# A change to a kernel

A Trainium2 kernel in raw Bass. Each change is traced through the code before it is run; then its result is given, and at the end why.

## The inputs

From the reference program:

~~~python
kernel_name = 'mk_macaron_d1_jaxref_r2_87d737'
~~~

The reference program's inputs, by name, type and shape:

~~~text
L0_attn_x: float32 [2, 4096, 512]
L0_attn_Wq: float32 [512, 512]
L0_attn_Wk: float32 [512, 512]
L0_attn_Wv: float32 [512, 512]
L0_attn_Wo: float32 [512, 512]
L0_attn_bo: float32 [512]
L0_ffn_attn_mask: bool [2048, 2048]
L0_ffn_Wg: float32 [512, 16]
L0_ffn_Wq: float32 [16, 512, 64]
L0_ffn_bq: float32 [16, 64]
L0_ffn_Wkv: float32 [16, 512, 128]
L0_ffn_bkv: float32 [16, 128]
L0_ffn_Wo: float32 [16, 64, 512]
L0_ffn_bo: float32 [512]
L0_ffn_ln_g: float32 [512]
L0_ffn_ln_b: float32 [512]
~~~

## The kernel

This version passes the check below. Parts that the changes do not touch are left out, as marked.

~~~python
from contextlib import ExitStack
import concourse.bass as bass
from concourse import mybir
P = 128
BATCH, LEN, E = 2, 4096, 512
H, D = 16, 32
QUADS = P // D
GROUPS = E // P
C = 128
CHUNKS = LEN // C
DA = D + 1
TOK = BATCH * C
# ... lines 13 to 15 left out
SUM_DOWN = 2.0 ** -27
# ... lines 17 to 19 left out
F16 = mybir.dt.float16
# ... lines 21 to 24 left out
HI, LO = 0, 1
PASSES = ((HI, HI), (HI, LO), (LO, HI))
K_STACK = (HI, HI, LO)
Q_STACK = (HI, LO, HI)
STACK = len(K_STACK) * D
RESTACKS = QUADS * len(K_STACK)
class Signal:
    def __init__(self, sem, per, by=1, base=0):
        self.sem, self.per, self.by, self.base = sem, per, by, base
    def at(self, i, k=0):
        return i * (self.per * self.by) + (self.base + self.by * (k + 1))
def wait(eng, signal, i, k=0):
    if isinstance(i, int) and i < 0:
        return
    eng.wait_ge(signal.sem, signal.at(i, k))
def build(nc, x, Wq, Wk, Wv, Wo, attn_bo, ln_g, ln_b, out):
    with ExitStack() as ctx:
        def sb(name, shape, dt=F32):
            return ctx.enter_context(nc.sbuf_tensor(name, shape, dt))
        def ps(name, shape=(P, E), dt=F32):
            return ctx.enter_context(nc.psum_tensor(name, list(shape), dt))
        def sem(name):
            return ctx.enter_context(nc.semaphore(name))
# ... lines 48 to 56 stand in the diff
        neg_half = sb("neg_half", [P, BATCH])
        half4 = sb("half4", [P, 4])
        wT = [sb(f"wT{m}", [P, 2, GROUPS, E], F16) for m in range(4)]
# ... lines 60 to 66 left out
        inv_scale = sb("inv_scale", [P, 2])
        f_bound = sb("f_bound", [P, 2])
        f_scale = sb("f_scale", [P, 2])
# ... lines 70 to 78 stand in the diff
        raw = sb("raw", [P, BATCH, 6])
        stat0 = sb("stat0", [P, BATCH, 2])
        stat1 = sb("stat1", [P, BATCH, 2])
        stat2 = sb("stat2", [P, BATCH, 2])
        var0 = sb("var0", [P, BATCH])
        var1 = sb("var1", [P, BATCH])
        var2 = sb("var2", [P, BATCH])
        rstd0 = sb("rstd0", [P, BATCH])
        rstd1 = sb("rstd1", [P, BATCH])
        rstd2 = sb("rstd2", [P, BATCH])
        minus_one = sb("minus_one", [P, BATCH])
        neg_mean = sb("neg_mean", [P, BATCH])
# ... lines 91 to 97 stand in the diff
        KS = [sb(f"KS{p}", [P, H, TOK], F16) for p in range(2)]
        KN = [sb(f"KN{p}", [P, BATCH, 2, E], F16) for p in range(2)]
        VN = [sb(f"VN{p}", [P, BATCH, 2, H, DA], F16) for p in range(2)]
        AM = sb("AM", [P, 4, E])
        A = sb("A", [P, BATCH, 2, GROUPS, E], F16)
        wnat = [A[:, m].rearrange("p f g q -> p (f g q)").bitcast(F32).rearrange("p (c e) -> p c e", c=GROUPS)
# ... lines 104 to 110 stand in the diff
        RDEN = sb("RDEN", [P, 2, H // 2])
        ATTN = sb("ATTN", [P, BATCH, E])
        AT = sb("AT", [P, BATCH, 2, E], F16)
        X2 = sb("X2", [P, BATCH, E])
        Y = sb("Y", [P, BATCH, E])
# ... lines 116 to 125 stand in the diff
        consts_done = sem("consts_done")
        pool_step = sem("pool_step")
# ... lines 128 to 145 left out
        x1bo_done = sig("x1bo_done", 1)
        g0_done, g2_done = sig("g0_done", 2), sig("g2_done", 2)
        x_gained, x1_done, xn_done = sig("x_gained", 2), sig("x1_done", 2), sig("xn_done", 2)
        xT_filled, xT_hi, xT_lo = sig("xT_filled", 2), sig("xT_hi", 2), sig("xT_lo", 2)
        q_filled, q_exp, q_relu = sig("q_filled", 2), sig("q_exp", 2), sig("q_relu", 2)
        q_phi, q_hi, q_lo = sig("q_phi", 2), sig("q_hi", 2), sig("q_lo", 2)
# ... lines 152 to 158 stand in the diff
        sc_copied, sc_cut = sig("sc_copied", 4), sig("sc_cut", 4)
# ... lines 160 to 167 stand in the diff
        y_stored = sig("y_stored", 1, 16)
        a_lo_even = sem("a_lo_even")
        last_var, last_rstd = sem("last_var"), sem("last_rstd")
# ... lines 171 to 177 stand in the diff
                self.t, self.r = t, r
                self.number = isinstance(t, int)
            def chunk(self, ahead):
                return self.t * 2 + (self.r + ahead)
            def parity(self, ahead):
                return (self.r + ahead) % 2
            def pair(self, ahead, by):
                return self.t * by + ((self.r + ahead) // 2 + 1) * by
            def has(self, ahead):
                return not self.number or 0 <= self.chunk(ahead) < steps
# ... lines 188 to 198 left out
        def pair_wait(eng, sems, st, ahead, by):
            eng.wait_ge(sems[st.parity(ahead)], st.pair(ahead, by))
        passed = {e: sem(f"passed_{e}") for e in ("sp", "pool", "dve")}
        def stand(eng, name):
            eng.sem_inc(passed[name], 1)
        block = ctx.enter_context(nc.Block())
        @block.sync
        def _(sp):
            def load_x(i):
                sp.dma_start(X[:, i], x[:, i * C:(i + 1) * C, :].rearrange("b p e -> p b e")).then_inc(x_loaded[i], 16)
            load_x(0)
            sp.dma_start(gain[:], ln_g.rearrange("(a n) -> a n", a=1).to_broadcast([P, E])).then_inc(norm_consts_loaded, 16)
            sp.dma_start(shift[:], ln_b.rearrange("(a n) -> a n", a=1).to_broadcast([P, E])).then_inc(norm_consts_loaded, 16)
            for m in W_ORDER:
                sp.dma_start(wnat[m], weights[m].rearrange("(c p) e -> p c e", p=P)).then_inc(w_loaded[m], 16)
            sp.dma_start(obias[:], attn_bo.rearrange("(a n) -> a n", a=1).to_broadcast([P, E])).then_inc(obias_loaded, 16)
            load_x(1)
            def body(st):
                n, p = st.chunk(1), st.parity(1)
                if st.has(4) and (not st.number or st.chunk(4) >= 2):
                    wait(sp, x_gained, st.chunk(2), 1)
                    stand(sp, "sp")
                    i = st.chunk(4)
                    start = i * C
                    sp.dma_start(X[:, st.parity(4)], x[:, bass.ds(start, C), :].rearrange("b p e -> p b e")).then_inc(x_loaded[st.parity(4)], 16)
# ... lines 224 to 235 stand in the diff
                                         KT[D * h:D * h + D, half]).then_inc(k_stacked[p], 16)
                if st.has(-1):
                    i = st.chunk(-1)
                    wait(sp, y_done, i, 1)
                    stand(sp, "sp")
                    sp.dma_start(out[:, bass.ds(i * C, C), :].rearrange("b p e -> p b e"), Y[:]).then_inc(y_stored.sem, 16)
                if st.has(0) and not st.has(1):
                    i = st.chunk(0)
                    for b in range(BATCH):
                        wait(sp, y_done, i, b)
                        sp.dma_start(out[b, i * C:(i + 1) * C, :], Y[:, b]).then_inc(y_stored.sem, 16)
            run_first(body)
            run(sp, body)
            sp.wait_ge(y_stored.sem, y_stored.at(steps - 2) + 16 * BATCH)
        @block.gpsimd
        def _(pool):
            g = nc.gpsimd
            count = [0]
            def link(ins):
                count[0] += 1
                ins.then_inc(pool_step, 1)
                pool.wait_ge(pool_step, count[0])
            g.memset(neg_half[:], -0.5)
            g.memset(half4[:], 0.5)
# ... lines 260 to 275 stand in the diff
                    wait(pool, rstd_done, prev)
                wait(pool, stat_done, i, 1)
                a, c = (1.0 + EPS, EPS * EPS) if double else (1.0, EPS)
                stand(pool, "pool")
                g.tensor_scalar(var[:], stat[:, :, 1], a, c, ALU.mult, ALU.add).then_inc(var_done.sem, 1)
                wait(pool, var_done, i)
                g.tensor_tensor(rstd_[:], var[:], neg_half[:], ALU.pow).then_inc(rstd_done.sem, 1)
            def norms(pair):
                at = slice(2 * pair, 2 * pair + 2)
                pool.wait_ge(norm2_done, pair + 1)
                g.partition_all_reduce(norm2_all[:, at], norm2[:, at], P, RMAX).then_inc(norm2_reduced, 1)
                pool.wait_ge(norm2_reduced, pair + 1)
                g.tensor_tensor(norm[:, at], norm2_all[:, at], half4[:, at], ALU.pow).then_inc(norm_done, 1)
            def body(st):
                s, n, f, back = st.chunk(0), st.chunk(1), st.chunk(2), st.chunk(-1)
                def x1_bias():
                    if not ATTEND:
                        pool.wait_ge(obias_loaded, 16)
                    wait(pool, x1_done, n, 1)
                    if st.has(-1):
                        wait(pool, x2_done, back, 1)
                    g.tensor_tensor(X1BO[:, st.parity(1)], X1[:],
                                    obias[:].unsqueeze(1).to_broadcast([P, BATCH, E]), ALU.add).then_inc(x1bo_done.sem, 1)
                def norm_offset():
# ... lines 300 to 303 left out
                    g.tensor_tensor(neg_mean[:], stat1[:, :, 0], minus_one[:], ALU.mult).then_inc(neg_mean_done.sem, 1)
                    wait(pool, neg_mean_done, f)
                    wait(pool, rstd1_done, f)
                    g.tensor_tensor(offset1[:], neg_mean[:], rstd1[:], ALU.mult).then_inc(offset1_done.sem, 1)
                def cut(b, hg):
# ... lines 309 to 312 left out
                    g.affine_select(out=am, in_=am, compare_op=ALU.is_ge, fill=0.0, base=0,
                                    pattern=[[0, QUADS], [1, C]], channel_multiplier=-1).then_inc(sc_cut.sem, 1)
                def split_a(b, hg):
                    k = b * GROUPS + hg
                    if not PROJECT and hg % 2 == 0:
                        return
# ... lines 319 to 330 stand in the diff
                def finish_last(b):
                    if b == 0:
                        wait(pool, y_done, back, 1)
                    wait(pool, stat2_done, s, b)
                    g.tensor_scalar(var2[:, b:b + 1], stat2[:, b, 1:2], 1.0 + EPS, EPS * EPS,
                                    ALU.mult, ALU.add).then_inc(last_var, 1)
# ... lines 337 to 339 left out
                def rstd0_of_x():
                    if PROJECT:
                        wait(pool, x1_done, n, 1)
# ... lines 343 to 350 left out
                PROJECT, ATTEND, FRONT, FINISH = st.has(1), st.has(0), st.has(2), st.has(-1)
# ... lines 352 to 383 left out
                if FRONT and not PROJECT:
                    norms(1)
                if ATTEND:
                    cut(1, 1)
                    split_a(1, 0)
                    split_a(1, 1)
# ... lines 390 to 400 stand in the diff
            run_first(body)
            run(pool, body)
        @block.scalar
        def _(act):
# ... lines 405 to 411 left out
            def w_half(j):
                m = W_ORDER[j]
                act.wait_ge(scales_done, j // 2 + 1)
                for c in range(GROUPS):
                    k = j * GROUPS + c
                    act.wait_ge(wT_filled, k + 1)
                    a.activation(wT[m][:, HI, c], W_BANKS[k][:], ACT.Copy, scale=w_scale[:, m:m + 1]).then_inc(wT_hi, 1)
            square(0)
            square(1)
            def body(st):
                s, n, f, back = st.chunk(0), st.chunk(1), st.chunk(2), st.chunk(-1)
                PROJECT, ATTEND, FRONT, FINISH = st.has(1), st.has(0), st.has(2), st.has(-1)
                def normalise(b):
# ... lines 425 to 427 left out
                    a.activation(XN[:, b], X1[:, b], ACT.Identity, bias=offset1[:, b:b + 1],
                                 scale=rstd1[:, b:b + 1]).then_inc(xn_done.sem, 1)
# ... lines 430 to 446 stand in the diff
                        wait(act, v_filled, n, 1)
                    a.activation(XT[:, HI, :, b * C:(b + 1) * C], TP[b][:].rearrange("p (c t) -> p c t", c=GROUPS),
                                 ACT.Copy, scale=X_UP).then_inc(xT_hi.sem, 1)
                def exp_relu_k(b):
# ... lines 451 to 472 stand in the diff
                    if FINISH:
                        wait(act, st_filled, back, 2 * b + 1)
                    a.activation(KN[st.parity(1)][:, b, HI], PHI[:, b], ACT.Copy, scale=f_scale[:, 1:2]).then_inc(k_hi.sem, 1)
                def copy_scores(b, hg):
                    k = b * GROUPS + hg
# ... lines 478 to 480 left out
                    elif FINISH:
                        wait(act, a_lo, back, k + 4)
                    a.activation(AM[:, k % 4], SC[hg % 2][:], ACT.Copy, scale=SUM_DOWN).then_inc(sc_copied.sem, 1)
                def split_a(b, hg):
                    k = b * GROUPS + hg
                    wait(act, sc_cut if hg % 2 else sc_masked, s, k // 2)
# ... lines 487 to 504 stand in the diff
                    if FINISH:
# ... lines 506 to 512 stand in the diff
                    act.wait_ge(consts_scaled, 2)
                    front_scale(0)
# ... lines 515 to 573 left out
                if FINISH:
                    back_scale(0, back)
                    back_scale(1, back)
                if PROJECT:
                    q_half(0)
# ... lines 579 to 594 stand in the diff
                    v_half(0)
                if ATTEND:
# ... lines 597 to 619 left out
        def _(dve):
            v = nc.vector
            count = [0]
            def link(ins):
                count[0] += 1
                ins.then_inc(dve_setup, 1)
                dve.wait_ge(dve_setup, count[0])
# ... lines 627 to 638 left out
            def row_sums(pair):
                at = slice(2 * pair, 2 * pair + 2)
# ... lines 641 to 643 left out
            def scales(pair):
                at = slice(2 * pair, 2 * pair + 2)
# ... lines 646 to 660 left out
            def w_low(j):
                m = W_ORDER[j]
                for c in range(GROUPS):
                    k = j * GROUPS + c
                    dve.wait_ge(wT_hi, k + 1)
                    v.scalar_tensor_tensor(wT[m][:, LO, c], W_BANKS[k][:], w_scale[:, m:m + 1], wT[m][:, HI, c],
                                           ALU.mult, ALU.subtract).then_inc(wT_lo, 1)
# ... lines 668 to 672 left out
            def body(st):
                s, n, f, back = st.chunk(0), st.chunk(1), st.chunk(2), st.chunk(-1)
                PROJECT, ATTEND, FRONT, FINISH = st.has(1), st.has(0), st.has(2), st.has(-1)
                def front_stats(b):
                    if b == 0:
                        pair_wait(dve, x_loaded, st, 2, 16)
                        if st.has(1):
                            wait(dve, var0_done, n)
                            wait(dve, x1_done, n, 1)
                            wait(dve, stat1_done, n, 1)
                    stats(X[:, st.parity(2), b], raw, stat0, stat0_raw, stat0_done, f, b)
# ... lines 684 to 694 stand in the diff
                    if b == 0:
# ... lines 696 to 702 stand in the diff
                    if b == 0 and st.has(1):
                        wait(dve, var1_done, n)
                    stats(X1[:, b], raw, stat1, stat1_raw, stat1_done, f, b)
                def x_low(b):
                    wait(dve, xT_hi, f, b)
                    v.scalar_tensor_tensor(XT[:, LO, :, b * C:(b + 1) * C],
                                           TP[b][:].rearrange("p (c t) -> p c t", c=GROUPS), X_UP,
                                           XT[:, HI, :, b * C:(b + 1) * C],
                                           ALU.mult, ALU.subtract).then_inc(xT_lo.sem, 1)
                def mask(b, hg):
# ... lines 713 to 720 left out
                    v.tensor_tensor(AM[:, k % 4].rearrange("p (h q) -> p h q", h=QUADS),
                                    SC[hg % 2][:].rearrange("p (h q) -> p h q", h=QUADS),
                                    causal[:].unsqueeze(1).to_broadcast([P, QUADS, C]),
                                    ALU.mult).then_inc(sc_masked.sem, 1)
                def split_a(b, hg):
                    k = b * GROUPS + hg
                    wait(dve, a_hi, s, k)
# ... lines 728 to 744 stand in the diff
                    v.scalar_tensor_tensor(KN[st.parity(1)][:, b, LO], PHI[:, b], f_scale[:, 1:2],
# ... lines 746 to 752 stand in the diff
                    k = 2 * b + hf
                    wait(dve, av_filled, s, k)
                    av = AV[hf][:, 0:2 * QUADS * DA].rearrange("p (h d) -> p h d", d=DA)
                    if b == 1:
                        wait(dve, attn_done, s, hf)
                    elif FINISH:
                        wait(dve, attn_done, back, 2 + hf)
                    v.tensor_scalar(DEN[:, hf], av[:, :, D], den_eps[:], None, ALU.add).then_inc(den_done.sem, 1)
                    wait(dve, den_done, s, k)
                    v.reciprocal(RDEN[:, hf], DEN[:, hf]).then_inc(rden_done.sem, 1)
                    wait(dve, rden_done, s, k)
                    if FINISH and hf == 0:
                        wait(dve, attnT_filled, back, b)
# ... lines 766 to 782 stand in the diff
                                           ALU.mult, ALU.subtract).then_inc(attnT_lo.sem, 1)
                def add_out(b):
                    wait(dve, out_filled, s, b)
                    if b == 0:
                        wait(dve, x1bo_done, s)
# ... lines 788 to 807 stand in the diff
                    if last:
                        wait(dve, y_stored, back)
# ... lines 810 to 816 stand in the diff
                    front_stats(1)
                if FRONT and not PROJECT:
# ... lines 819 to 828 left out
                    x_low(1)
                    row_sums(1)
                    w_low(1)
                    scales(1)
                    return
# ... lines 834 to 839 stand in the diff
                    mask(1, 0)
                    split_a(0, 2)
                    mask(1, 2)
                    quotient(0, 0)
                    split_a(1, 0)
                    quotient(0, 1)
                    split_a(1, 2)
# ... lines 847 to 854 stand in the diff
                    add_out(1)
                    back_gain(1, s, True)
                    back_y(0, s, True)
                    back_y(1, s, True)
# ... lines 859 to 891 left out
                    low_q(0)
                if ATTEND:
# ... lines 894 to 927 stand in the diff
                if FRONT:
                    x_low(1)
# ... lines 930 to 934 left out
        def _(pe):
            t_ = nc.tensor
            pe.wait_ge(consts_done, 1)
            pe.wait_ge(zeroed, 1)
            def w_transposes(first, last):
                for k in range(first, last):
                    m, c = W_ORDER[k // GROUPS], k % GROUPS
                    pe.wait_ge(w_loaded[m], 16)
                    if k >= W_REUSE:
                        pe.wait_ge(wT_lo, k - len(SC + AV) + 1)
                    for o in range(GROUPS):
                        ins = t_.transpose(W_BANKS[k][:, o * P:(o + 1) * P],
                                           wnat[m][:, o, c * P:(c + 1) * P], ident[:])
                    ins.then_inc(wT_filled, 1)
# ... lines 949 to 968 stand in the diff
                        for c, w, m in todo:
                            ins = t_.matmul(PJ[pr][:, g * TOK:(g + 1) * TOK], wT[0][:, w, c, fb * P:(fb + 1) * P],
                                            XT[:, m, c, :], start=(c, w, m) == todo[0], stop=(c, w, m) == todo[-1])
                    ins.then_inc(q_filled.sem, 1)
                def project_k(b):
                    if not ATTEND:
                        pe.wait_ge(wT_lo, GROUPS)
                    wait(pe, xT_lo, n, b)
                    if FINISH:
                        wait(pe, x2_done, back, b)
                    elif ATTEND:
                        wait(pe, v_lo, s, b)
                    project(1, b, k_filled)
# ... lines 982 to 1003 stand in the diff
                        pair_wait(pe, q_stacked, st, 0, 16 * RESTACKS)
                        pair_wait(pe, k_stacked, st, 0, 16 * RESTACKS)
                    reader = sc_copied if hg % 2 else sc_masked
# ... lines 1007 to 1010 left out
                    for h in range(QUADS):
                        head = hg * QUADS + h
                        ins = t_.matmul(SC[hg % 2][:, h * C:(h + 1) * C], KS[cur][0:STACK, head, b * C:(b + 1) * C],
                                        QS[cur][0:STACK, head, b * C:(b + 1) * C], start=True, stop=True)
                    ins.then_inc(sc_filled.sem, 1)
                def attend(b, hf):
                    wait(pe, a_lo, s, b * GROUPS + 2 * hf + 1)
                    if not PROJECT:
                        pe.wait_ge(a_lo_even, 2 * b + hf + 1)
                    if FINISH and hf == 0:
                        wait(pe, s_lo, back, b)
                    if b == 1:
                        wait(pe, attn_done, s, hf)
                    elif FINISH:
                        wait(pe, attn_done, back, 2 + hf)
                    for g in range(2):
                        hg = 2 * hf + g
                        w_ = QUADS * DA
# ... lines 1029 to 1031 left out
                        for h in range(QUADS):
                            for w, m in PASSES:
                                ins = t_.matmul(AV[hf][:, g * w_ + h * DA:g * w_ + (h + 1) * DA],
                                                A[:, b, w, hg, h * C:(h + 1) * C], VN[cur][:, b, m, hg * QUADS + h, :],
                                                start=False, stop=(h == QUADS - 1 and (w, m) == PASSES[-1]))
                    ins.then_inc(av_filled.sem, 1)
# ... lines 1038 to 1071 stand in the diff
                    w_transposes(0, W_REUSE)
                    x_transposes(0)
# ... lines 1074 to 1109 left out
                if ATTEND:
                    scores(0, 2)
# ... lines 1112 to 1120 stand in the diff
                    scores(1, 0)
                    attend(0, 0)
# ... lines 1123 to 1169 left out
~~~

## The check

Each version is built for the chip and then run in the instruction-level simulator with its race detector on. The run must end, and the outputs must be finite and agree with the reference within bounds. A version can fail by a data race, a semaphore race, a deadlock, NaN or inf, wrong values, a read of memory that it has not written, or a refusal by the build. The simulator fills memory that was never written with NaN and refuses most reads of bytes that still belong to an earlier tile. The race detector takes semaphore waits and drains, with what follows from them, as order. Queue order serves between TensorE's matmuls and transposes, except in the row-tile case below; on another engine it does not order a compute instruction's write after an earlier compute instruction's read, whatever the distance. It also counts as data races, when nothing orders them, two engines on one PSUM bank and 32-partition quadrant, reads included; two matmuls from different row tiles of one tiling mode into one bank and quadrant; and two Pool instructions in which different Q7 cores both read or both write the same 16 partitions, the cores being counted from each operand's start partition. A wait on an engine's compute instruction covers its earlier compute instructions. Most reads of SBUF or PSUM bytes last written under another tensor's name are refused, padding included.

## Change 1, to the kernel above

~~~diff
--- before.py
+++ after.py
@@ -48,9 +48,8 @@
         def sig(name, per, by=1, base=0):
             return Signal(sem(name), per, by, base)
         ident = sb("ident", [P, P])
-        ident16 = sb("ident16", [P, P], F16)
         causal = sb("causal", [P, P])
-        blocks = sb("blocks", [P, QUADS, DA])
+        diag = sb("diag", [P, QUADS])
         gain = sb("gain", [P, E])
         shift = sb("shift", [P, E])
         obias = sb("obias", [P, E])
@@ -70,9 +69,6 @@
         den_eps = sb("den_eps", [P, 1])
         out_scale = sb("out_scale", [P, 1])
         X = sb("X", [P, 2, BATCH, E])
-        G0 = sb("G0", [P, BATCH, E])
-        G2 = sb("G2", [P, BATCH, E])
-        GAINED = sb("GAINED", [P, BATCH, E])
         X1 = sb("X1", [P, BATCH, E])
         X1BO = sb("X1BO", [P, 2, BATCH, E])
         XN = sb("XN", [P, BATCH, E])
@@ -91,7 +87,6 @@
         offset1 = sb("offset1", [P, BATCH])
         XT = sb("XT", [P, 2, GROUPS, TOK], F16)
         PHI = sb("PHI", [P, 4, E])
-        RELU = sb("RELU", [P, 2, E])
         QT = [sb(f"QT{p}", [P, 2, GROUPS, TOK], F16) for p in range(2)]
         KT = sb("KT", [P, 2, GROUPS, TOK], F16)
         QS = [sb(f"QS{p}", [P, H, TOK], F16) for p in range(2)]
@@ -104,7 +99,6 @@
                 for m in range(2)]
         wnat += [QS[m][:].rearrange("p h t -> p (h t)").bitcast(F32).rearrange("p (c e) -> p c e", c=GROUPS)
                  for m in range(2)]
-        DELTA = sb("DELTA", [P, 2, 2 * QUADS * DA])
         S = sb("S", [P, BATCH, 2, 2 * QUADS * DA])
         SH = sb("SH", [P, BATCH, 2, 2, 2 * QUADS * DA], F16)
         DEN = sb("DEN", [P, 2, H // 2])
@@ -116,10 +110,10 @@
         raw2 = sb("raw2", [P, BATCH, 6])
         wsq = Y[:, 0]
         TP = [ps(f"TP{i}") for i in range(2)]
-        PJ = [ps(f"PJ{i}") for i in range(2)]
+        PJ2 = ps("PJ", (P, 2, E))
+        PJ = [PJ2[:, i] for i in range(2)]
         SC = [ps(f"SC{i}") for i in range(2)]
         AV = [ps(f"AV{i}") for i in range(2)]
-        TP16 = [t[:].bitcast(F16) for t in TP]
         w_loaded = [sem(f"w_loaded{m}") for m in range(4)]
         norm_consts_loaded = sem("norm_consts_loaded")
         obias_loaded = sem("obias_loaded")
@@ -152,7 +146,7 @@
         k_filled, k_exp, k_relu = sig("k_filled", 2), sig("k_exp", 2), sig("k_relu", 2)
         k_phi, k_hi, k_lo = sig("k_phi", 2), sig("k_hi", 2), sig("k_lo", 2)
         v_filled, v_hi, v_lo = sig("v_filled", 2), sig("v_hi", 2), sig("v_lo", 2)
-        kT_filled, kT_copied = sig("kT_filled", 2), sig("kT_copied", 2)
+        k_turned = sig("k_turned", BATCH, 16)
         q_stacked = [sem(f"q_stacked{p}") for p in range(2)]
         k_stacked = [sem(f"k_stacked{p}") for p in range(2)]
         sc_filled, sc_masked = sig("sc_filled", 8), sig("sc_masked", 4)
@@ -160,8 +154,8 @@
         a_hi, a_lo = sig("a_hi", 8), sig("a_lo", 8)
         av_filled, den_done, rden_done, attn_done = (sig("av_filled", 4), sig("den_done", 4),
                                                      sig("rden_done", 4), sig("attn_done", 4))
-        st_filled, delta_done = sig("st_filled", 4), sig("delta_done", 4)
-        s_added, s_hi, s_lo = sig("s_added", 4), sig("s_hi", 2), sig("s_lo", 2)
+        st_filled = sig("st_filled", 4)
+        s_added, s_hi, s_lo = sig("s_added", 2), sig("s_hi", 2), sig("s_lo", 2)
         attnT_filled, attnT_hi, attnT_lo = sig("attnT_filled", 2), sig("attnT_hi", 2), sig("attnT_lo", 2)
         out_filled, x2_done = sig("out_filled", 2), sig("x2_done", 2)
         x2_gained, y_done = sig("x2_gained", 2), sig("y_done", 2)
@@ -171,7 +165,7 @@
         steps = CHUNKS
         weights = (Wq, Wk, Wv, Wo)
         W_ORDER = (1, 0, 2, 3)
-        W_BANKS = PJ + (SC + AV) * 3 + SC
+        W_BANKS = [PJ2[:, i] for i in range(2)] + (SC + AV) * 3 + SC
         W_REUSE = len(PJ + SC + AV)
         class Step:
             def __init__(self, t, r):
@@ -224,12 +218,22 @@
                 if st.has(1):
                     if st.has(-1):
                         wait(sp, sc_filled, st.chunk(-1), 7)
+                        stand(sp, "sp")
+                    if st.has(0):
+                        pair_wait(sp, k_stacked, st, 0, 16 * RESTACKS)
+                        stand(sp, "sp")
+                    for b in range(BATCH):
+                        wait(sp, k_lo, n, b)
+                        stand(sp, "sp")
+                        sp.dma_start_transpose(KT[:, :, :, b * C:(b + 1) * C].rearrange("p f c t -> p (f c) t"),
+                                               KN[p][:, b].rearrange("p f e -> p (f e)")).then_inc(k_turned.sem, 16)
                     for half, j in sorted((half, j) for j, half in enumerate(Q_STACK)):
                         wait(sp, q_lo if half == LO else q_hi, n, 1)
                         for h in range(QUADS):
                             sp.dma_start(QS[p][D * j:D * j + D, h::QUADS, :],
                                          QT[p][D * h:D * h + D, half]).then_inc(q_stacked[p], 16)
-                    wait(sp, kT_copied, n, 1)
+                    wait(sp, k_turned, n, BATCH - 1)
+                    stand(sp, "sp")
                     for j, half in enumerate(K_STACK):
                         for h in range(QUADS):
                             sp.dma_start(KS[p][D * j:D * j + D, h::QUADS, :],
@@ -260,16 +264,15 @@
             g.memset(minus_one[:], -1.0)
             g.memset(ident[:], 0.0)
             link(g.memset(causal[:], SUM_DOWN))
-            g.memset(blocks[:], SUM_DOWN)
+            g.memset(diag[:], SUM_DOWN)
             link(g.affine_select(out=ident[:], in_=ident[:], compare_op=ALU.not_equal, fill=1.0, base=0,
                                  pattern=[[-1, P]], channel_multiplier=1))
             link(g.affine_select(out=causal[:], in_=causal[:], compare_op=ALU.is_ge, fill=0.0, base=0,
                                  pattern=[[1, P]], channel_multiplier=-1))
-            link(g.affine_select(out=blocks[:], in_=blocks[:], compare_op=ALU.is_ge, fill=0.0, base=0,
-                                 pattern=[[-D, QUADS], [0, DA]], channel_multiplier=1))
-            link(g.affine_select(out=blocks[:], in_=blocks[:], compare_op=ALU.is_ge, fill=0.0, base=D - 1,
-                                 pattern=[[D, QUADS], [0, DA]], channel_multiplier=-1))
-            g.tensor_copy(ident16[:], ident[:]).then_inc(consts_done, 1)
+            link(g.affine_select(out=diag[:], in_=diag[:], compare_op=ALU.is_ge, fill=0.0, base=0,
+                                 pattern=[[-D, QUADS]], channel_multiplier=1))
+            g.affine_select(out=diag[:], in_=diag[:], compare_op=ALU.is_ge, fill=0.0, base=D - 1,
+                            pattern=[[D, QUADS]], channel_multiplier=-1).then_inc(consts_done, 1)
             pool.wait_ge(zeroed, 1)
             def rstd(var, var_done, rstd_, rstd_done, stat, stat_done, i, prev, double):
                 if prev is not None:
@@ -319,12 +322,6 @@
                     wait(pool, a_hi, s, k)
                     g.tensor_tensor(A[:, b, LO, hg], AM[:, k % 4], A[:, b, HI, hg],
                                     ALU.subtract).then_inc(a_lo.sem, 1 if PROJECT else 2)
-                def add_s(b, hf):
-                    wait(pool, delta_done, s, 2 * b + hf)
-                    if hf == 0 and st.has(-1):
-                        wait(pool, s_hi, back, b)
-                        wait(pool, s_lo, back, b)
-                    g.tensor_tensor(S[:, b, hf], S[:, b, hf], DELTA[:, hf], ALU.add).then_inc(s_added.sem, 1)
                 def split_s(b):
                     wait(pool, s_hi, s, b)
                     g.tensor_tensor(SH[:, b, LO], S[:, b], SH[:, b, HI], ALU.subtract).then_inc(s_lo.sem, 1)
@@ -390,11 +387,6 @@
                     cut(1, 3)
                     split_a(1, 2)
                     split_a(1, 3)
-                    add_s(0, 0)
-                    add_s(0, 1)
-                if ATTEND:
-                    add_s(1, 0)
-                    add_s(1, 1)
                 if ATTEND:
                     split_s(0)
                     split_s(1)
@@ -430,17 +422,21 @@
                 def front_scale(b):
                     wait(act, rstd0_done, f)
                     if PROJECT:
-                        wait(act, x_gained, n, b)
-                    a.activation(G0[:, b], gain[:], ACT.Identity, bias=1.0, scale=rstd0[:, b:b + 1]).then_inc(g0_done.sem, 1)
+                        wait(act, xT_lo, n, b)
+                    a.activation(TP[b][:], gain[:], ACT.Identity, bias=1.0, scale=rstd0[:, b:b + 1]).then_inc(g0_done.sem, 1)
                 def back_scale(b, i, last=False):
                     if last:
                         act.wait_ge(last_rstd, b + 1)
-                        wait(act, x2_gained, back, b)
+                        wait(act, attnT_lo, s, b)
                     else:
                         wait(act, rstd2_done, i)
-                        if st.has(-2):
-                            wait(act, x2_gained, st.chunk(-2), b)
-                    a.activation(G2[:, b], gain[:], ACT.Identity, bias=1.0, scale=rstd2[:, b:b + 1]).then_inc(g2_done.sem, 1)
+                        if FRONT:
+                            wait(act, x1_done, f, b)
+                        elif PROJECT:
+                            wait(act, xT_lo, n, b)
+                        else:
+                            wait(act, attnT_lo, back, b)
+                    a.activation(TP[b][:], gain[:], ACT.Identity, bias=1.0, scale=rstd2[:, b:b + 1]).then_inc(g2_done.sem, 1)
                 def x_half(b):
                     wait(act, xT_filled, f, b)
                     if PROJECT:
@@ -451,22 +447,20 @@
                     wait(act, k_filled, n, b)
                     if ATTEND:
                         wait(act, k_lo, s, b)
-                        wait(act, q_phi, s, b)
-                    a.activation(PHI[:, b], PJ[b][:], ACT.Exp, scale=inv_scale[:, 1:2]).then_inc(k_exp.sem, 1)
-                    a.activation(RELU[:, b], PJ[b][:], ACT.Relu, scale=inv_scale[:, 1:2]).then_inc(k_relu.sem, 1)
+                    a.activation(PHI[:, b], PJ[b], ACT.Exp, scale=inv_scale[:, 1:2]).then_inc(k_exp.sem, 1)
+                    a.activation(PJ[b], PJ[b], ACT.Relu, scale=inv_scale[:, 1:2]).then_inc(k_relu.sem, 1)
                 def exp_relu_q(pr):
                     wait(act, q_filled, n, pr)
                     if ATTEND:
-                        wait(act, q_lo, s, pr)
-                    wait(act, k_phi, n, pr)
-                    a.activation(PHI[:, 2 + pr], PJ[pr][:], ACT.Exp, scale=inv_scale[:, 0:1]).then_inc(q_exp.sem, 1)
-                    a.activation(RELU[:, pr], PJ[pr][:], ACT.Relu, scale=inv_scale[:, 0:1]).then_inc(q_relu.sem, 1)
+                        wait(act, q_phi, s, pr)
+                    a.activation(PHI[:, 2 + pr], PJ[pr], ACT.Exp, scale=inv_scale[:, 0:1]).then_inc(q_exp.sem, 1)
+                    a.activation(PJ[pr], PJ[pr], ACT.Relu, scale=inv_scale[:, 0:1]).then_inc(q_relu.sem, 1)
                 def q_half(pr):
                     wait(act, q_phi, n, pr)
                     if FINISH and pr == 0:
                         wait(act, av_filled, back, 3)
                         pair_wait(act, q_stacked, st, -1, 16 * RESTACKS)
-                    a.activation(QT[st.parity(1)][:, HI, 2 * pr:2 * pr + 2], PHI[:, 2 + pr].rearrange("p (g t) -> p g t", g=2),
+                    a.activation(QT[st.parity(1)][:, HI, 2 * pr:2 * pr + 2], PJ[pr].rearrange("p (g t) -> p g t", g=2),
                                  ACT.Copy, scale=f_scale[:, 0:1]).then_inc(q_hi.sem, 1)
                 def k_half(b):
                     wait(act, k_phi, n, b)
@@ -487,18 +481,11 @@
                     if hg == 0 and FINISH:
                         wait(act, av_filled, back, 2 * b + 1)
                     a.activation(A[:, b, HI, hg], AM[:, k % 4], ACT.Copy).then_inc(a_hi.sem, 1)
-                def kT(b):
-                    wait(act, kT_filled, n, b)
-                    if ATTEND and b == 0:
-                        pair_wait(act, k_stacked, st, 0, 16 * RESTACKS)
-                    a.activation(KT[:, :, :, b * C:(b + 1) * C],
-                                 TP16[b].rearrange("p (f c t) -> p f c t", f=2, c=GROUPS),
-                                 ACT.Copy).then_inc(kT_copied.sem, 1)
                 def v_half(b):
                     wait(act, v_filled, n, b)
                     if FINISH:
                         wait(act, st_filled, back, 2 * b + 1)
-                    a.activation(VN[st.parity(1)][:, b, HI, :, 0:D], PJ[b][:].rearrange("p (h d) -> p h d", h=H),
+                    a.activation(VN[st.parity(1)][:, b, HI, :, 0:D], PJ[b].rearrange("p (h d) -> p h d", h=H),
                                  ACT.Copy, scale=V_SCALE).then_inc(v_hi.sem, 1)
                 def attn_half(b):
                     wait(act, attnT_filled, s, b)
@@ -506,7 +493,7 @@
                         wait(act, out_filled, back, b)
                     a.activation(AT[:, b, HI], TP[b][:], ACT.Copy, scale=ATTN_UP).then_inc(attnT_hi.sem, 1)
                 def s_half(b):
-                    wait(act, s_added, s, 2 * b + 1)
+                    wait(act, s_added, s, b)
                     wait(act, av_filled, s, 2 * b + 1)
                     a.activation(SH[:, b, HI], S[:, b], ACT.Copy).then_inc(s_hi.sem, 1)
                 if FRONT and not PROJECT:
@@ -579,16 +566,12 @@
                     q_half(1)
                 if ATTEND:
                     copy_scores(1, 1)
-                if PROJECT:
-                    kT(0)
                 if ATTEND:
                     split_a(1, 0)
                     split_a(1, 1)
                 if FRONT and PROJECT and not ATTEND:
                     normalise(0)
                     normalise(1)
-                if PROJECT:
-                    kT(1)
                 if ATTEND:
                     copy_scores(1, 3)
                 if PROJECT:
@@ -684,11 +667,7 @@
                 def front_gain(b):
                     wait(dve, stat0_done, f, b)
                     wait(dve, g0_done, f, b)
-                    if st.has(-2):
-                        wait(dve, y_done, st.chunk(-2), b)
-                    elif PROJECT:
-                        wait(dve, x1_done, n, b)
-                    v.scalar_tensor_tensor(GAINED[:, b], X[:, st.parity(2), b], stat0[:, b, 0:1], G0[:, b],
+                    v.scalar_tensor_tensor(TP[b][:], X[:, st.parity(2), b], stat0[:, b, 0:1], TP[b][:],
                                            ALU.subtract, ALU.mult).then_inc(x_gained.sem, 1)
                 def front_x1(b):
                     wait(dve, x_gained, f, b)
@@ -696,7 +675,7 @@
                         if st.has(1):
                             wait(dve, x1bo_done, n)
                             wait(dve, xn_done, n, 1)
-                    v.scalar_tensor_tensor(X1[:, b], GAINED[:, b], stat0[:, b, 0:1], shift[:],
+                    v.scalar_tensor_tensor(X1[:, b], TP[b][:], stat0[:, b, 0:1], shift[:],
                                            ALU.add, ALU.add).then_inc(x1_done.sem, 1)
                 def front_stats1(b):
                     wait(dve, x1_done, f, b)
@@ -728,17 +707,17 @@
                     v.tensor_tensor(A[:, b, LO, hg], AM[:, k % 4], A[:, b, HI, hg], ALU.subtract).then_inc(a_lo_even, 1)
                 def phi_q(pr):
                     wait(dve, q_relu, n, pr)
-                    v.scalar_tensor_tensor(PHI[:, 2 + pr], PHI[:, 2 + pr], 1.0, RELU[:, pr],
+                    v.scalar_tensor_tensor(PJ[pr], PHI[:, 2 + pr], 1.0, PJ[pr],
                                            ALU.min, ALU.add).then_inc(q_phi.sem, 1)
                 def low_q(pr):
                     wait(dve, q_hi, n, pr)
                     v.scalar_tensor_tensor(QT[st.parity(1)][:, LO, 2 * pr:2 * pr + 2],
-                                           PHI[:, 2 + pr].rearrange("p (g t) -> p g t", g=2), f_scale[:, 0:1],
+                                           PJ[pr].rearrange("p (g t) -> p g t", g=2), f_scale[:, 0:1],
                                            QT[st.parity(1)][:, HI, 2 * pr:2 * pr + 2],
                                            ALU.mult, ALU.subtract).then_inc(q_lo.sem, 1)
                 def phi_k(b):
                     wait(dve, k_relu, n, b)
-                    v.scalar_tensor_tensor(PHI[:, b], PHI[:, b], 1.0, RELU[:, b],
+                    v.scalar_tensor_tensor(PHI[:, b], PHI[:, b], 1.0, PJ[b],
                                            ALU.min, ALU.add).then_inc(k_phi.sem, 1)
                 def low_k(b):
                     wait(dve, k_hi, n, b)
@@ -746,7 +725,7 @@
                                            KN[st.parity(1)][:, b, HI], ALU.mult, ALU.subtract).then_inc(k_lo.sem, 1)
                 def low_v(b):
                     wait(dve, v_hi, n, b)
-                    v.scalar_tensor_tensor(VN[st.parity(1)][:, b, LO, :, 0:D], PJ[b][:].rearrange("p (h d) -> p h d", h=H),
+                    v.scalar_tensor_tensor(VN[st.parity(1)][:, b, LO, :, 0:D], PJ[b].rearrange("p (h d) -> p h d", h=H),
                                            V_SCALE, VN[st.parity(1)][:, b, HI, :, 0:D],
                                            ALU.mult, ALU.subtract).then_inc(v_lo.sem, 1)
                 def quotient(b, hf):
@@ -766,17 +745,18 @@
                     v.tensor_tensor(ATTN[:, b, hf * (E // 2):(hf + 1) * (E // 2)].rearrange("p (h d) -> p h d", d=D),
                                     av[:, :, 0:D], RDEN[:, hf].unsqueeze(2).to_broadcast([P, H // 2, D]),
                                     ALU.mult).then_inc(attn_done.sem, 1)
-                def delta(b, hf):
-                    k = 2 * b + hf
-                    wait(dve, st_filled, s, k)
-                    if b == 1:
-                        wait(dve, s_added, s, hf)
-                    elif FINISH:
-                        wait(dve, s_added, back, 2 + hf)
-                    v.tensor_tensor(DELTA[:, hf].rearrange("p (g w) -> p g w", g=2),
-                                    PJ[hf][:, 0:2 * QUADS * DA].rearrange("p (g w) -> p g w", g=2),
-                                    blocks[:].rearrange("p h d -> p (h d)").unsqueeze(1).to_broadcast([P, 2, QUADS * DA]),
-                                    ALU.mult).then_inc(delta_done.sem, 1)
+                def add_s(b):
+                    wait(dve, st_filled, s, 2 * b + 1)
+                    if FINISH:
+                        wait(dve, s_hi, back, b)
+                        wait(dve, s_lo, back, b)
+                    new = PJ2[:].rearrange("p f (g w) -> p (f g) w", g=2)
+                    old = S[:, b].rearrange("p f (g w) -> p (f g) w", g=2)
+                    for h in range(QUADS):
+                        at = slice(h * DA, (h + 1) * DA)
+                        ins = v.scalar_tensor_tensor(old[:, :, at], new[:, :, at], diag[:, h:h + 1], old[:, :, at],
+                                                     ALU.mult, ALU.add)
+                    ins.then_inc(s_added.sem, 1)
                 def attn_low(b):
                     wait(dve, attnT_hi, s, b)
                     v.scalar_tensor_tensor(AT[:, b, LO], TP[b][:], ATTN_UP, AT[:, b, HI],
@@ -788,20 +768,14 @@
                         if FINISH:
                             wait(dve, y_done, back, 1)
                             wait(dve, var2_done, back)
-                    v.scalar_tensor_tensor(X2[:, b], PJ[b][:], out_scale[:], X1BO[:, st.parity(0), b],
+                    v.scalar_tensor_tensor(X2[:, b], PJ[b], out_scale[:], X1BO[:, st.parity(0), b],
                                            ALU.mult, ALU.add).then_inc(x2_done.sem, 1)
                     wait(dve, x2_done, s, b)
                     stats(X2[:, b], raw2, stat2, stat2_raw, stat2_done, s, b)
                 def back_gain(b, i, last=False):
-                    if FRONT:
-                        wait(dve, x1_done, f, b)
-                    elif PROJECT:
-                        wait(dve, x1_done, n, b)
-                    elif last:
-                        wait(dve, y_done, back, b)
                     wait(dve, stat2_done, i, b)
                     wait(dve, g2_done, i, b)
-                    v.scalar_tensor_tensor(GAINED[:, b], X2[:, b], stat2[:, b, 0:1], G2[:, b],
+                    v.scalar_tensor_tensor(TP[b][:], X2[:, b], stat2[:, b, 0:1], TP[b][:],
                                            ALU.subtract, ALU.mult).then_inc(x2_gained.sem, 1)
                 def back_y(b, i, last=False):
                     wait(dve, x2_gained, i, b)
@@ -810,7 +784,7 @@
                     elif b == 0:
                         if st.has(-2):
                             wait(dve, y_stored, st.chunk(-2))
-                    v.scalar_tensor_tensor(Y[:, b], GAINED[:, b], stat2[:, b, 0:1], shift[:],
+                    v.scalar_tensor_tensor(Y[:, b], TP[b][:], stat2[:, b, 0:1], shift[:],
                                            ALU.add, ALU.add).then_inc(y_done.sem, 1)
                 if FRONT:
                     front_stats(0)
@@ -834,6 +808,8 @@
                 if ATTEND and not PROJECT:
                     back_gain(0, back)
                     back_gain(1, back)
+                    back_y(0, back)
+                    back_y(1, back)
                     mask(0, 0)
                     mask(0, 2)
                     split_a(0, 0)
@@ -847,8 +823,6 @@
                     quotient(1, 0)
                     quotient(1, 1)
                     attn_low(0)
-                    back_y(0, back)
-                    back_y(1, back)
                     attn_low(1)
                     add_out(0)
                     back_gain(0, s, True)
@@ -894,34 +868,31 @@
                     mask(1, 0)
                 if FINISH:
                     back_gain(0, back)
+                    back_gain(1, back)
                 if ATTEND:
                     quotient(0, 0)
                 if PROJECT:
                     low_q(1)
                 if ATTEND:
                     mask(1, 2)
-                if FINISH:
-                    back_gain(1, back)
-                if PROJECT:
-                    low_v(0)
-                if ATTEND:
-                    quotient(0, 1)
-                    delta(0, 0)
-                if PROJECT:
-                    low_v(1)
-                if ATTEND:
-                    quotient(1, 0)
-                    delta(0, 1)
-                    attn_low(0)
-                    quotient(1, 1)
-                    delta(1, 0)
-                    delta(1, 1)
-                    attn_low(1)
-                if FRONT:
-                    x_low(0)
                 if FINISH:
                     back_y(0, back)
                     back_y(1, back)
+                if PROJECT:
+                    low_v(0)
+                if ATTEND:
+                    quotient(0, 1)
+                if PROJECT:
+                    low_v(1)
+                if ATTEND:
+                    quotient(1, 0)
+                    add_s(0)
+                    attn_low(0)
+                    quotient(1, 1)
+                    add_s(1)
+                    attn_low(1)
+                if FRONT:
+                    x_low(0)
                 if ATTEND:
                     add_out(0)
                     add_out(1)
@@ -949,20 +920,20 @@
             def body(st):
                 s, n, f, back = st.chunk(0), st.chunk(1), st.chunk(2), st.chunk(-1)
                 PROJECT, ATTEND, FRONT, FINISH = st.has(1), st.has(0), st.has(2), st.has(-1)
-                cur, nxt = st.parity(0), st.parity(1)
+                cur = st.parity(0)
                 def x_transposes(b):
                     wait(pe, xn_done, f, b)
                     if ATTEND:
                         wait(pe, attnT_lo, s, b)
-                    elif PROJECT:
-                        wait(pe, kT_copied, n, b)
+                    else:
+                        wait(pe, x1_done, f, b)
                     for c in range(GROUPS):
                         ins = t_.transpose(TP[b][:, c * P:(c + 1) * P], XN[:, b, c * P:(c + 1) * P], ident[:])
                     ins.then_inc(xT_filled.sem, 1)
                 def project_q(pr):
                     if not ATTEND:
                         pe.wait_ge(wT_lo, 2 * GROUPS)
-                    wait(pe, k_relu, n, pr)
+                    wait(pe, k_phi, n, pr)
                     for g in range(2):
                         fb = 2 * pr + g
                         todo = [(c, w, m) for c in range(GROUPS) for w, m in PASSES]
@@ -982,22 +953,14 @@
                 def project_v(b):
                     if not ATTEND:
                         pe.wait_ge(wT_lo, 3 * GROUPS)
-                    wait(pe, q_relu, n, b)
+                    wait(pe, q_lo, n, b)
                     project(2, b, v_filled)
                 def project(m_, b, filled):
                     todo = [(c, w, m) for c in range(GROUPS) for w, m in PASSES]
                     for c, w, m in todo:
-                        ins = t_.matmul(PJ[b][:], XT[:, w, c, b * C:(b + 1) * C], wT[m_][:, m, c, :],
+                        ins = t_.matmul(PJ[b], XT[:, w, c, b * C:(b + 1) * C], wT[m_][:, m, c, :],
                                         start=(c, w, m) == todo[0], stop=(c, w, m) == todo[-1])
                     ins.then_inc(filled.sem, 1)
-                def k_transposes(b):
-                    wait(pe, k_lo, n, b)
-                    wait(pe, xT_lo, n, b)
-                    for half in (HI, LO):
-                        for c in range(GROUPS):
-                            at = (half * GROUPS + c) * P
-                            ins = t_.transpose(TP16[b][:, at:at + P], KN[nxt][:, b, half, c * P:(c + 1) * P], ident16[:])
-                    ins.then_inc(kT_filled.sem, 1)
                 def scores(b, hg):
                     k = b * GROUPS + hg
                     if k == 0:
@@ -1038,34 +1001,32 @@
                 def update(b, hf):
                     w_ = QUADS * DA
                     if b == 1:
-                        wait(pe, delta_done, s, hf)
+                        wait(pe, s_added, s, 0)
                     else:
                         wait(pe, v_lo, n, hf)
                     for g in range(2):
                         hg = 2 * hf + g
                         for w, m in PASSES:
-                            ins = t_.matmul(PJ[hf][:, g * w_:(g + 1) * w_], KN[cur][:, b, w, hg * P:(hg + 1) * P],
+                            ins = t_.matmul(PJ[hf][:, g * (E // 2):g * (E // 2) + w_], KN[cur][:, b, w, hg * P:(hg + 1) * P],
                                             VN[cur][:, b, m, hg * QUADS:(hg + 1) * QUADS, :],
                                             start=(w, m) == PASSES[0], stop=(w, m) == PASSES[-1])
                     ins.then_inc(st_filled.sem, 1)
                 def attn_transposes(b):
                     wait(pe, attn_done, s, 2 * b + 1)
-                    if PROJECT:
-                        wait(pe, kT_copied, n, b)
-                    else:
-                        wait(pe, attnT_lo, back, b)
+                    if FINISH:
+                        wait(pe, y_done, back, b)
                     for c in range(GROUPS):
                         ins = t_.transpose(TP[b][:, c * P:(c + 1) * P], ATTN[:, b, c * P:(c + 1) * P], ident[:])
                     ins.then_inc(attnT_filled.sem, 1)
                 def project_out(b):
                     wait(pe, attnT_lo, s, b)
                     if PROJECT:
-                        wait(pe, delta_done, s, 2 + b)
+                        wait(pe, s_added, s, 1)
                     else:
                         wait(pe, x2_done, back, b)
                     todo = [(c, w, m) for c in range(GROUPS) for w, m in PASSES]
                     for c, w, m in todo:
-                        ins = t_.matmul(PJ[b][:], AT[:, b, w, c * C:(c + 1) * C], wT[3][:, m, c, :],
+                        ins = t_.matmul(PJ[b], AT[:, b, w, c * C:(c + 1) * C], wT[3][:, m, c, :],
                                         start=(c, w, m) == todo[0], stop=(c, w, m) == todo[-1])
                     ins.then_inc(out_filled.sem, 1)
                 if FRONT and not PROJECT:
@@ -1112,9 +1073,6 @@
                     scores(0, 3)
                 if PROJECT and (FINISH or not ATTEND):
                     project_q(1)
-                if PROJECT:
-                    k_transposes(0)
-                    k_transposes(1)
                 if PROJECT and not ATTEND:
                     w_transposes(3 * GROUPS, 4 * GROUPS)
                 if ATTEND:
~~~

### Trace

1. The diff, in order.
 - `ident16`, `blocks` go; `diag` [P,4] arrives.
 - `G0`, `G2`, `GAINED`, `RELU`, `DELTA` go; their values move into PSUM `TP[b]` and `PJ[b]`, or vanish.
 - `PJ` becomes two views of `PJ2` (P,2,512) fp32; `TP16` goes; `W_BANKS` follows.
 - `kT_filled`/`kT_copied` become `k_turned` (per 2, by 16); `delta_done` goes; `s_added` is 2 per chunk.
 - SP: two `dma_start_transpose` from `KN[p]` to `KT`.
 - Pool: `diag` setup; `add_s` goes.
 - ACT: `front_scale`/`back_scale` write `TP[b]`; Relu writes `PJ[b]` in place; `q_half` reads `PJ`; `kT` goes.
 - DVE: gain, x1 and y go through `TP[b]`; `phi_q` writes `PJ`; `add_s` replaces `delta`; calls reordered.
 - PE: waits of `x_transposes`, `project_q`, `project_v`, `update`, `attn_transposes` and `project_out` change; `update` columns become g*256; `k_transposes` goes.

2. `diag`. The two selects keep p-32h >= 0 and 31+32h-p >= 0, so column h holds 2^-27 on partitions 32h..32h+31 and 0 elsewhere. The memset of `diag` precedes the linked select of `ident`; Pool waits on that later instruction, which covers the memset. The first `diag` select is linked and the second carries `consts_done`. Each byte is written under its own name before a read. Closed.

3. PSUM count: `TP` 2 + `PJ2` 2 + `SC` 2 + `AV` 2 = 8 banks. A row of `PJ2` is 512*4 = 2048 bytes, so each `PJ[i]` is one bank and each matmul stays in one bank. SBUF only shrinks.

4. The transpose. Source `KN[p][:, b]` is [128, 1024] fp16; the destination is [128, 8, 128], with f stride 4*256 and c stride 256, so `(f c)` merges. out[p, j, t] = in[t, 128j+p], as the removed PE transposes gave. By the Trainium skill's DMA page the transpose must be issued from SP or ACT, in 2-byte elements, into SBUF, with partitions a multiple of 16 and 32-byte alignment; the b offset is 256 bytes. Only SP issues it, so there is one stream.
 Does `k_turned` have an ambiguous wait? Chunk 0 waits for 0*32+32 = 32, chunk 1 for 64: the full totals, with none in flight from the next chunk since SP waits first. Source: `wait(sp, k_lo, n, b)`, where `low_k` itself waits `k_hi`. Destination: the earlier readers are chunk s's stack DMAs, closed by `pair_wait(sp, k_stacked, st, 0, 16 * RESTACKS)`.

5. `TP[b]` in a middle trip. `front_scale` waits `xT_lo` n; `front_gain` waits `g0_done`; `front_x1` waits `x_gained`; `back_scale` waits `x1_done` f; `back_gain` waits `g2_done`; `back_y` waits `x2_gained`; `attn_transposes` waits `y_done` back; `x_transposes` waits `attnT_lo` s. Does any writer overtake a reader? Each wait names the previous owner's last access. At the end, with neither FRONT nor PROJECT, `back_scale` takes `attnT_lo` back, and `last` takes `attnT_lo` s. The first step uses `x1_done` f. The chain holds.

6. `PJ[b]` between engines. `project_q` waits `k_phi`, so Relu's result has been consumed by `phi_k`. `q_half` waits `q_phi`, `low_q` waits `q_hi`, `project_v` waits `q_lo`. `update(0, hf)` waits `v_lo`; `update(1, hf)` waits `s_added` for b = 0; `project_out` waits `s_added` for b = 1. No two engines are left unordered on these banks.

7. `add_s`. Each trip h = 0..3 covers columns 33h..33h+32 of each group of 132, inside the 256-column groups of `PJ2`, all of which `update` wrote. There is one PSUM tensor input, and `diag[:, h:h+1]` is a pointer scalar. The four writes to `S` are disjoint. The old readers of `S` are closed by `s_hi` and `s_lo` back. `s_half` waits 2s+b+1, matching two increments per chunk.
 Could PE reach `update(1, ...)` before the attention that `quotient(1, 0)` needs, now that `add_s(0)` follows that quotient? The PE order there is left out, so nothing is concluded.

8. Accesses on one engine, ACT first. `exp_relu_k` now reads:
 `a.activation(PHI[:, b], PJ[b], ACT.Exp, ...).then_inc(k_exp.sem, 1)`
 `a.activation(PJ[b], PJ[b], ACT.Relu, ...).then_inc(k_relu.sem, 1)`
 Exp reads all 2048 bytes per partition of bank `PJ[b]`; the next instruction writes the same bytes. Does something order that write after Exp's read? The waits in the function are `k_filled` and, under ATTEND, `k_lo` s; both come before Exp. No `wait(act, k_exp, n, b)` stands between the two lines, which are adjacent and printed whole. Before the change Relu wrote `RELU[:, b]`, so both instructions only read the bank and no such order was needed.
 Queue order: the check says that on an engine other than TensorE it does not order a write after an earlier read, whatever the distance. The Trainium skill on ScalarE has back-to-back ACTIVATEs overlapping by about 93 ns, so start order is not completion order. The suspicion stands.

9. First trip by hand: n = 0, b = 0, no ATTEND. ACT passes `k_filled` at 0*2+1 = 1, issues Exp (increments `k_exp` to 1), then Relu at once with no wait on 1. Reads by Exp and writes by Relu share `PJ[0]` unordered. b = 1 repeats it on `PJ[1]`. A middle trip and the last projecting step add only `k_lo` s before Exp.

10. `exp_relu_q` has the same shape: Exp of `PJ[pr]` into `PHI[:, 2 + pr]`, then Relu in place, and `q_exp` is not waited on between them. `phi_q` reads and writes `PJ[pr]` inside one instruction, after `q_relu`, so it adds no second pair.

11. Other same-engine pairs. In DVE, `front_gain` then `front_x1` has `x_gained`, and `back_gain` then `back_y` has `x2_gained`. The next writer of `TP` after them is ACT or PE, with its own waits. Nothing there.

12. Weighing. Banks, shapes, the transpose and the cross-engine chains hold on the printed lines. The certain fault is the in-place Relu over a bank that the unwaited Exp on the same engine reads, present from the first key projection on every schedule. A possible PE/DVE cycle rests on unseen lines and ranks below. The forecast is a data race reported on `PJ[0]` between Exp and Relu.

Verdict before the run: it fails with a data race (chance of passing: 7 in 100).

### Result

The version passed the check. It also gave the right result on a Trainium2 chip.

## Why change 1 passed

A near version deadlocked:

~~~text
DeadlockException: Deadlock detected!
simulate(): machine quiescent with 14 timeline(s) still parked — deadlock:
  Core 0: DVE waits for ACT, ACT waits for PE, PE waits for DVE.
  The program has branches, so an instruction said to be still to come may never run.
  Core 0: DVE is stuck at I-3363 (TensorScalarPtr, kernel.py:762): attnT_hi (Sem179) is 62 and must be >= 63. ACT I-2034 (Activation, kernel.py:494) would add 1, but comes 1 instruction after I-2033, where ACT is stuck; 1 more instruction would add to it.
[cut]
~~~

From that version to this one:

~~~diff
--- before.py
+++ after.py
@@ -809,4 +809,6 @@
                     back_gain(0, back)
                     back_gain(1, back)
+                    back_y(0, back)
+                    back_y(1, back)
                     mask(0, 0)
                     mask(0, 2)
@@ -822,6 +824,4 @@
                     quotient(1, 1)
                     attn_low(0)
-                    back_y(0, back)
-                    back_y(1, back)
                     attn_low(1)
                     add_out(0)
~~~

The place that the near version broke is the last attending step, where `TP[b]` passes from the output norm to the attention transposes. PE in `attn_transposes(b)` runs `wait(pe, y_done, back, b)`. DVE raises `y_done` in `back_y(b, back)`, and later in its own queue waits for `attnT_hi` in `attn_low(b)`. So `back_y` must come first.

In the near version's tail, `attn_low(0)` stood before both `back_y` calls. The message fits: with s = 31 and b = 0, `attnT_hi` must reach 31*2+1 = 63 and stood at 62. ACT's `attn_half(0)` waits `attnT_filled`, PE waits `y_done` of chunk 30, and DVE is parked in front of the call that gives it. The message names the three engines; that PE's wait is this one is likely.

Here `back_y(0, back)` and `back_y(1, back)` directly follow the two `back_gain` calls. They need only `x2_gained` and, at b = 0, `y_stored` of chunk 29, and neither depends on this step's transposes. The middle step also has `back_y` before `attn_low`.

The rule comes from the code: a wait must not precede, on its own queue, what its producer awaits.

The trace in hindsight. Steps 8 to 10 went wrong. They took `a.activation(PJ[b], PJ[b], ACT.Relu, ...)` after Exp on the same bank as a race, and step 12 called it certain and forecast a data race. The check's wording does not order such a write by the queue, yet the run reported none and the chip's result was right; nothing printed says why. The Trainium skill's PSUM page calls ScalarE's queue strict FIFO. Relu also has to read each element before writing it, so its write likely trails Exp's read. The 93 ns overlap shows that the instructions overlap, not that Relu's write passes Exp's read. Step 12's "on every schedule" had no such support.

Step 5 said "The chain holds" after matching owners of `TP[b]`, without walking DVE's printed tail order against `y_done` and `attnT_hi`. That order, the real risk, was visible in the moved `back_y` lines. Step 7's possible cycle concerned `update` and `quotient(1, 0)`; the passing run did not deadlock.

To carry over. When a buffer moves into a bank that several engines hand round, walk each engine's call order in every step variant, the tail included, and check that no wait stands before the instruction that its producer needs.
